# A change to a kernel

A Trainium2 kernel in Tile. Each change is traced through the code before it is run; then its result is given, and at the end why.

## The inputs

From the reference program:

~~~python
kernel_name = 'mk_gnn_preln_d4_gnn_r16_1c521f'
~~~

The reference program's inputs, by name, type and shape:

~~~text
x: float32 [3125, 256]
src: int32 [103125]
dst: int32 [103125]
edge_attr_18: float32 [103125, 18]
edge_attr_64: float32 [103125, 64]
edge_type_8: int32 [103125]
edge_weight: float32 [103125]
L0_gnn_Wqkv: float32 [256, 512]
L0_gnn_bqkv: float32 [512]
L0_gnn_Wk_rpe: float32 [18, 128]
L0_gnn_bk_rpe: float32 [128]
L0_gnn_Wq_rpe: float32 [18, 128]
L0_gnn_bq_rpe: float32 [128]
L1_gnn_Wq: float32 [256, 256]
L1_gnn_bq: float32 [256]
L1_gnn_Wk: float32 [256, 256]
L1_gnn_bk: float32 [256]
L1_gnn_Wv: float32 [256, 256]
L1_gnn_bv: float32 [256]
L1_gnn_We: float32 [64, 32]
L1_gnn_be: float32 [32]
L1_gnn_Wo: float32 [256, 256]
L1_gnn_bo: float32 [256]
L1_gnn_ln1_g: float32 [256]
L1_gnn_ln1_b: float32 [256]
L1_gnn_ln2_g: float32 [256]
L1_gnn_ln2_b: float32 [256]
L1_gnn_W1: float32 [256, 1024]
L1_gnn_b1: float32 [1024]
L1_gnn_W2: float32 [1024, 256]
L1_gnn_b2: float32 [256]
L1_gnn_alpha: float32 [1]
L1_gnn_beta: float32 [1]
L2_gnn_weight: float32 [8, 256, 256]
L2_gnn_gamma: float32 [256]
L2_gnn_beta: float32 [256]
L3_gnn_W: float32 [256, 256]
L3_gnn_attn_l: float32 [4, 64]
L3_gnn_attn_r: float32 [4, 64]
L3_gnn_bias: float32 [256]
~~~

## The kernel

This version passes the check below. Parts that the changes do not touch are left out, as marked.

~~~python
import numpy as np
import concourse.bacc as bacc
import concourse.bass as bass
import concourse.tile as tile
from concourse import mybir
from concourse.bass_utils import run_bass_kernel_spmd
F32 = mybir.dt.float32
F32R = mybir.dt.float32r
BF16 = mybir.dt.bfloat16
I32 = mybir.dt.int32
I16 = mybir.dt.int16
AF = mybir.ActivationFunctionType
OP = mybir.AluOpType
AX = mybir.AxisListType
PSUM = bass.MemoryType.PSUM
# ... lines 16 to 18 left out
CT = 34
CAP = 128 * CT
EP = E + CAP
# ... lines 22 to 24 left out
RW = 400
def run(steps):
    while True:
# ... lines 28 to 34 left out
    def add(self, steps, first=False):
        self.steps.insert(0 if first else len(self.steps), steps)
# ... lines 37 to 40 left out
class Gnn:
    def __init__(self, tc, I, O):
        self.tc, self.nc, self.I, self.O = tc, tc.nc, I, O
        self.behind = []
    def pool(self, name, bufs, space=None):
        return (self.tc.tile_pool(name=name, bufs=bufs, space=space) if space
                else self.tc.tile_pool(name=name, bufs=bufs))
    def rstd(self, pool, mv, P=NB, tag=""):
# ... lines 49 to 54 left out
        yield from self.pause(3)
# ... lines 56 to 58 left out
    def pause(self, n):
        for _ in range(n):
            yield
# ... lines 62 to 72 left out
    def transpose(self, pool, ps, x, name, gb=None, tag="tp"):
# ... lines 74 to 77 left out
        yield from self.pause(2)
        t = pool.tile([128, 2, NB], F32, name=name)
        if gb is None:
            nc.scalar.copy(t, p)
# ... lines 82 to 90 left out
    def split(self, hilo, x):
        nc = self.nc
        nc.scalar.copy(hilo[:, 0], x)
        nc.vector.tensor_sub(hilo[:, 1], x, hilo[:, 0].bitcast(F32))
    def split3(self, pool, parts, x, scale=1.0):
# ... lines 96 to 99 left out
        nc.scalar.copy(parts[:, 1], r)
# ... lines 101 to 111 left out
    def run(self, upto=4):
        tc, nc = self.tc, self.nc
        with self.pool("const", 1) as self.c, self.pool("dram", 1, DRAM) as self.d:
            self.constants()
            self.memory()
            with (self.pool("pa", 1) as a, self.pool("pw", 2) as w, self.pool("tl", 3) as l,
                  self.pool("pps", 1, PSUM) as ps, self.pool("pp", 2, PSUM) as pp):
# ... lines 119 to 193 left out
    def offset(self, row, b, eng=None):
        eng = eng or self.nc.sync
        if len(self.behind) > 1 and eng is self.nc.sync:
            with self.tc.issue_after(self.behind[-2].ins):
                return eng.value_load(row[0:1, b:b + 1], min_val=0, max_val=E)
        return eng.value_load(row[0:1, b:b + 1], min_val=0, max_val=E)
# ... lines 200 to 203 left out
    def prologue(self, a, w, ps):
        tc, nc, I = self.tc, self.nc, self.I
# ... lines 206 to 232 left out
        for b in range(B):
            eng = nc.sync if b % 2 else nc.scalar
            win = bass.ds(self.offset(self.rp_dst, b, eng), CAP)
# ... lines 236 to 248 left out
        G = 31
# ... lines 250 to 291 left out
        for k, rp, bd in ((1, self.rp_dst, self.BD), (2, self.rp_src, self.BS)):
            cn = a.tile([1, B], F32, name="cn%d" % k)
            nc.vector.tensor_sub(cn, rp[:, 1:], rp[:, :B])
            nc.vector.tensor_scalar(cn, cn, CAP + 0.5, 0.0, op0=OP.is_gt, op1=OP.add,
# ... lines 296 to 318 left out
        nc.sync.dma_start(self.SPAN.rearrange("b p k -> p b k"), sp)
        z = a.tile([128, RW], F32, name="z")
        nc.vector.memset(z, 0.0)
        for t in range(CT):
            nc.scalar.dma_start(self.R[E + t * 128:E + (t + 1) * 128], z)
        src, dst, rel = (meta[:, :, :, k] for k in range(3))
        dl = a.tile(sh, F32, name="dl")
        nc.vector.tensor_sub(dl, dst, self.iota_n[:, :B, None].to_broadcast(sh))
        bad = a.tile(sh, F32, name="bad")
        b2 = a.tile(sh, F32, name="b2")
        nc.vector.tensor_scalar(b2, dl, 0.0, None, op0=OP.is_lt)
        nc.vector.scalar_tensor_tensor(bad, dl, NB - 0.5, b2, op0=OP.is_gt, op1=OP.add)
        chi = a.tile(sh, I32, name="chi")
        nc.vector.tensor_scalar(chi, src, -62.0, 1.0 / NB, op0=OP.add, op1=OP.mult)
        chb = a.tile(sh, BF16, name="chb")
        nc.vector.tensor_copy(chb, chi)
        clo = a.tile(sh, F32, name="clo")
        nc.vector.scalar_tensor_tensor(clo, chi, -float(NB), src, op0=OP.mult, op1=OP.add)
        nc.vector.scalar_tensor_tensor(clo, bad, 1000.0, clo, op0=OP.mult, op1=OP.add)
        clb = a.tile(sh, BF16, name="clb")
        nc.vector.tensor_copy(clb, clo)
        nc.vector.tensor_scalar_mul(bad, bad, float(1 << 20))
        si = a.tile(sh, I32, name="si")
        nc.vector.tensor_copy(si, src)
        ix = a.tile(sh, I32, name="ix")
        nc.vector.scalar_tensor_tensor(ix, src, 8.0, rel, op0=OP.mult, op1=OP.add)
        for d, t in ((self.srcD, si), (self.ixD, ix), (self.ewD, ew), (self.dlD, dl), (self.hiD, chb),
                     (self.loD, clb), (self.badD, bad)):
            nc.sync.dma_start(d, t)
        for nm, t, r in (("r0", dl, self.DLR), ("r1", clo, self.LOR)):
            q = a.tile([CT, B, 128], BF16, name=nm)
            for b0 in range(0, B, 4):
                n = min(4, B - b0)
                p = ps.tile([CT, 4, 128], F32, name="pr")
                for i in range(n):
                    nc.tensor.transpose(p[:, i], t[:, b0 + i], self.ident)
                nc.scalar.copy(q[:, b0:b0 + n], p[:, :n])
            nc.sync.dma_start(r.rearrange("b t p -> t b p"), q)
    def l0_tables(self, a, l, pp):
        nc, I = self.nc, self.I
        w0 = a.tile([128, 2, 512], F32, name="w0")
        self.load_w(w0, I["L0_gnn_Wqkv"])
        b0 = a.tile([1, 512], F32, name="b0")
        nc.sync.dma_start(b0, I["L0_gnn_bqkv"].rearrange("(o n) -> o n", o=1))
        for b in range(B):
            sl = slice(b * NB, (b + 1) * NB)
            x = l.tile([NB, D], F32, name="x")
            nc.sync.dma_start(x, I["x"][sl])
            h = l.tile([NB, D], F32, name="h")
            run(self.norm(l, x, h, AF.Relu))
            hT = run(self.transpose(l, pp, h, "hT"))
            p = pp.tile([NB, 512], F32, name="p")
            nc.tensor.matmul(p, lhsT=self.ones[0:1, :NB], rhs=b0, start=True, stop=False)
            for k in range(2):
                nc.tensor.matmul(p, lhsT=hT[:, k], rhs=w0[:, k], start=False, stop=k == 1)
            kv2 = l.tile([NB, 2, 384], F32R, name="kv2")
            self.split(kv2, p[:, 128:])
            q3 = l.tile([NB, 3, 128], BF16, name="q3")
            self.split3(l, q3, p[:, :128], 8.0 ** -0.5)
            nc.sync.dma_start(self.T0kv[sl], kv2.bitcast(F32))
            nc.scalar.dma_start(self.T0q[sl], q3)
    def rows_of(self, pool, rows, b, t0, t1, name):
        r = pool.tile([NB, (t1 - t0) * 128], BF16, name=name)
        self.nc.sync.dma_start(r, bass.AP(tensor=rows.tensor, offset=rows.offset + (b * CT + t0) * 128,
                                          ap=[[0, NB], [1, (t1 - t0) * 128]]))
        return r
    def onehot_edges(self, eng, o, ids, t0, t1):
        n = t1 - t0
        eng.tensor_tensor(
            o, ids[:, t0:t1, None].to_broadcast([128, n, NB]),
            self.iota_f[:, None, :NB].to_broadcast([128, n, NB]), op=OP.is_equal)
        return o
    def onehot_act(self, pool, neg, t0, t1, name):
        nc = self.nc
        o = pool.tile([128, t1 - t0, NB], F32, name=name)
        for t in range(t0, t1):
            nc.scalar.activation(o[:, t - t0], self.iota_f[:, :NB], AF.Abs, bias=neg[:, t:t + 1])
        nc.scalar.activation(o, o, AF.Relu, bias=self.ones[:, 0:1], scale=-1.0)
        return o
    def l0_edges(self):
# ... lines 399 to 405 stand in the diff
            rp2 = c.tile([128, 2, 256], F32R, name="rp2")
            zr = c.tile([128, 512], F32, name="zr")
            nc.vector.memset(zr, 0.0)
            nc.vector.tensor_copy(rp2.rearrange("p k n -> p (k n)"), zr)
            nc.vector.tensor_copy(rp2[0:19, 0], rpe)
            nc.vector.tensor_copy(rp2[32:51, 0], rpe)
            nc.vector.tensor_sub(rp2[0:19, 1], rpe, rp2[0:19, 0].bitcast(F32))
            nc.vector.tensor_sub(rp2[32:51, 1], rpe, rp2[0:19, 0].bitcast(F32))
            eas = [c.tile([128, CAP], F32R, name="eas%d" % i) for i in range(2)]
# ... lines 415 to 426 stand in the diff
            mask = c.tile([128, 128], BF16, name="mask")
            nc.vector.tensor_scalar(mask, self.iota_f, self.iota_p, -2.0, op0=OP.is_le, op1=OP.mult)
            nit = c.tile([128, NB, CT], BF16, name="nit")
            nc.gpsimd.iota(nit, pattern=[[1, NB], [0, CT]], base=0, channel_multiplier=0,
                           allow_small_or_imprecise_dtypes=True)
            lo = self.keep(c, self.loD, BF16, "lo")
# ... lines 433 to 438 stand in the diff
                if b not in wins:
                    wins[b] = bass.ds(nc.sync.value_load(self.rp_dst[0:1, b:b + 1], min_val=0, max_val=E), CAP)
                if what == "ids":
                    ohls[b] = self.rows_of(c, self.LOR, b, 0, CT, "ohl")
                elif what == "features":
                    for k in range(2):
                        nc.sync.dma_start(eas[b % 2][32 * k:32 * k + 19].bitcast(F32), self.EAS[k][:, wins[b]])
                elif what == "nodes":
# ... lines 447 to 453 stand in the diff
                    h = slice(i * CAP // 2, (i + 1) * CAP // 2)
                    nc.vector.tensor_scalar(ohl[:, h], ohl[:, h], self.iota_p[:NB], None, op0=OP.is_equal)
                    yield
                oh = w.tile([128, B, CT], BF16, name="oh")
                nc.vector.tensor_tensor(oh, hi[:, b, None].to_broadcast([128, B, CT]), nit[:, :B], op=OP.is_equal)
                yield
                m2 = m2s[b] = c.tile([128, 2, CT, B], F32, name="m2")
                active.add(earlier(b, oh))
                ol = c.tile([128, NB, CT], BF16, name="ol")
                for i in range(5):
                    h = slice(i * B, (i + 1) * B)
                    nc.vector.tensor_tensor(ol[:, h], lo[:, b, None].to_broadcast([128, B, CT]), nit[:, h],
                                            op=OP.is_equal)
                    yield
                Xn = c.tile([NB, B, CT + 1], F32, name="Xn")
                for g in range(2):
                    p = ps1.tile([128, 17, B], F32, name="sm", bufs=2)
                    for u in range(17):
                        t = g * 17 + u
                        nc.tensor.matmul(p[:NB, u], lhsT=ol[:, :, t], rhs=oh[:, :, t], start=True, stop=True)
                        if u % 6 == 5:
                            yield
                    yield from self.pause(2)
                    nc.scalar.copy(Xn[:, :, 1 + g * 17:18 + g * 17].rearrange("p h t -> p t h"), p[:NB])
                nc.vector.tensor_copy(Xn[:, :, 0], Xs[b - 1][:, :, CT] if b else self.S0)
                yield
                X = Xs[b] = w.tile([NB, B, CT + 1], F32, name="X")
                f = "p h t -> p (h t)"
                nc.vector.tensor_tensor_scan(X.rearrange(f), keep[:NB].rearrange(f), Xn.rearrange(f), 0.0,
                                             op0=OP.mult, op1=OP.add)
                yield from self.pause(2)
                Xp = w.tile([NB, 2, B, CT + 1], BF16, name="Xs")
                nc.scalar.copy(Xp[:, 0], X)
                yield from self.pause(2)
                nc.vector.tensor_sub(Xp[:, 1], X, Xp[:, 0])
                yield from self.pause(2)
                for g in range(2):
                    p = ps1.tile([128, 17, B], F32, name="sm", bufs=2)
                    for u in range(17):
                        t = g * 17 + u
# ... lines 494 to 506 stand in the diff
                    nc.vector.reduce_sum(rk[:, k], m2[:, k], axis=AX.X)
                    yield
                nc.vector.tensor_add(rk[:, 0], rk[:, 0], rk[:, 1])
                yield
                poss[b] = w.tile([128, CT], I32, name="pos")
                nc.vector.tensor_add(poss[b], rk[:, 0], bad[:, b])
            def earlier(b, oh):
                ohl, m2 = ohls[b], m2s[b]
                last = None
                for t0 in range(0, CT, 4):
                    n = min(4, CT - t0)
                    p = ps1.tile([128, 4, 128], F32, name="eq")
                    for i in range(n):
                        o = ohl[:, (t0 + i) * 128:(t0 + i + 1) * 128]
                        nc.tensor.matmul(p[:, i], lhsT=o, rhs=o, start=True, stop=False)
                        nc.tensor.matmul(p[:, i], lhsT=self.identb, rhs=mask, start=False, stop=True)
                    if last:
                        nc.vector.tensor_mul(*last)
# ... lines 525 to 548 stand in the diff
                if g % 4 == 0:
                    n = min(8, CT - 2 * g) * 128
                    if part == 0:
                        hot[k] = self.rows_of(w3, self.DLR, b, 2 * g, 2 * g + n // 128, "ohr")
                    else:
                        oht = w3.tile([NB, n], F32R, name="oht")
                        nc.vector.tensor_scalar(oht, hot[k], self.iota_p[:NB], None, op0=OP.is_equal)
                        hot[k] = oht
            def project(k, u, part):
                b, g = divmod(k, G)
                if u == 0 and part == 0:
                    ps_[k] = ps.tile([128, 2, 512], F32, name="p")
                p, t = ps_[k], 2 * g + u
                if part == 0:
                    for h in range(2):
                        nc.tensor.matmul(p[:, u, 0:256], lhsT=eas[b % 2][:, t::CT], rhs=rp2[:, h], start=h == 0,
                                         stop=False, skip_group_check=True)
                else:
                    i = t % 8 * 128
                    for h in range(2):
                        nc.tensor.matmul(p[:, u, 128:512], lhsT=hot[k - g % 4][:, i:i + 128], rhs=kvs[b][:, h],
                                         start=False, stop=h == 1, skip_group_check=True)
            def row(k, part):
                if part == 0:
                    rows[k] = [rw.tile([128, 2, RW], F32, name="row")]
                    nc.scalar.copy(rows[k][0][:, :, 0:384], ps_[k][:, :, 128:512])
                elif part == 1:
                    rows[k].append(w.tile([128, 2, 128], F32, name="qk"))
                    nc.vector.tensor_mul(rows[k][1], ps_.pop(k)[:, :, 0:128], rows[k][0][:, :, 0:128])
                else:
                    nc.vector.reduce_sum(rows[k][0][:, :, 384:400],
                                         rows[k][1].rearrange("p t (h d) -> p t h d", h=16), axis=AX.X)
            def scatter(k, u):
                b, g = divmod(k, G)
                t = 2 * g + u
                i = nc.gpsimd.indirect_dma_start(
                    out=self.R, out_offset=bass.IndirectOffsetOnAxis(ap=poss[b][:, t:t + 1], axis=0),
                    in_=rows[k][0][:, u], in_offset=None, bounds_check=E - 1, oob_is_err=False)
                if k or u:
                    tc.declare_no_dep(i.ins, group="scatter", reason="the rows are distinct")
                tc.add_to_no_dep_group("scatter", i.ins)
            for what in ("ids", "more"):
                load(0, what)
            K = B * G
            k = -G
            while k < K:
                if k % G == 0 and k // G + 1 < B:
                    b = k // G + 1
                    load(b, "nodes")
                    load(b, "features")
                    active.add(places(b))
                    active.add(features(b))
                for i in range(3):
                    if i == 0:
                        if 0 <= k + 6 < K:
                            onehot(k + 6, 0)
                    if i == 1 and 0 <= k + 4 < K:
                        onehot(k + 4, 1)
# ... lines 607 to 614 stand in the diff
                k += 1
    def seg_masks(self, w, ps, ids, H):
        nc = self.nc
        d = w.tile([128, CT + 1], F32, name="d")
        nc.vector.memset(d[:, 0:CT + 1:CT], -BIG)
        dt = w.tile([128, CT - 1], F32, name="dt")
        nc.vector.tensor_tensor(dt, ids[:, 1:], ids[:, :-1], op=OP.not_equal)
        yield
        nc.vector.tensor_scalar_mul(d[:, 1:CT], dt, -BIG)
        yield
        nf = w.tile([128, H, CT], F32, name="nf")
        nc.scalar.copy(nf, d[:, None, 0:CT].to_broadcast([128, H, CT]))
        nb = w.tile([128, H, CT], F32, name="nb")
        nc.scalar.copy(nb, d[:, None, 1:CT + 1].to_broadcast([128, H, CT]))
        p = ps.tile([H, 2, 128], F32, name="sp")
        nc.tensor.transpose(p[:, 0], ids[:, 0:1].to_broadcast([128, H]), self.ident)
        nc.tensor.transpose(p[:, 1], ids[:, CT - 1:CT].to_broadcast([128, H]), self.ident)
        yield from self.pause(3)
        si = w.tile([H, 128, 2], F32, name="si")
        nc.scalar.copy(si, p.rearrange("h k p -> h p k"))
        si = si.rearrange("h p k -> h (p k)")
        yield from self.pause(3)
        e = w.tile([H, 257], F32, name="e")
        nc.vector.memset(e[:, 0:257:256], -BIG)
        et = w.tile([H, 255], F32, name="et")
        nc.vector.tensor_tensor(et, si[:, 1:], si[:, :-1], op=OP.not_equal)
        yield
        nc.vector.tensor_scalar_mul(e[:, 1:256], et, -BIG)
        return nf, nb, e
    def seg_shift(self, w, ps, sc, masks, H):
        nc = self.nc
        nf, nb, e = masks
        def scan(name, neg, x, back, shape):
            o = w.tile(shape, F32, name=name)
            f = "p a b -> p (a b)"
            of, nf_, xf = ((t.rearrange(f) if len(t.shape) == 3 else t) for t in (o, neg, x))
            if back:
                of, nf_, xf = of[:, ::-1], nf_[:, ::-1], xf[:, ::-1]
            nc.vector.tensor_tensor_scan(of, nf_, xf, -BIG, op0=OP.add, op1=OP.max)
            return o
        s3 = [128, H, CT]
        F = scan("F", nf, sc, False, s3)
        yield
        G = scan("G", nb, F, True, s3)
        yield
        p = ps.tile([H, 2, 128], F32, name="sp")
        nc.tensor.transpose(p[:, 0], G[:, :, 0], self.ident)
        nc.tensor.transpose(p[:, 1], G[:, :, CT - 1], self.ident)
        yield from self.pause(3)
        q = w.tile([H, 128, 2], F32, name="q2")
        nc.scalar.copy(q, p.rearrange("h k p -> h p k"))
        yield from self.pause(3)
        F2 = scan("F2", e[:, 0:256], q, False, [H, 256])
        yield
        G2 = scan("G2", e[:, 1:257], F2, True, [H, 256])
        yield
        g2 = G2.rearrange("h (p k) -> h k p", k=2)
        r = ps.tile([128, 2, H], F32, name="sp")
        for k in range(2):
            nc.tensor.transpose(r[:, k], g2[:, k], self.ident[:H, :H])
        yield from self.pause(3)
        nc.scalar.copy(G[:, :, 0:CT:CT - 1], r.rearrange("p k h -> p h k"))
        yield
        F = scan("F", nf, G, False, s3)
        yield
        G = scan("G", nb, F, True, s3)
        yield
        nc.vector.tensor_sub(sc, sc, G)
    def l0_attend(self):
        tc, nc, I = self.tc, self.nc, self.I
        GS = [(t, min(t + 4, CT)) for t in range(0, CT, 4)]
        OTHER = (4, 8)
        G, K = len(GS), B * len(GS)
        with (self.pool("a1", 1) as a1, self.pool("aw", 2) as w, self.pool("ao", 4) as ohp,
              self.pool("ak", 5) as kp, self.pool("av", 19) as vp, self.pool("as", 1) as sg, self.pool("af", 1) as f,
              self.pool("aq", 3, PSUM) as pq, self.pool("ap", 1, PSUM) as ps, tc.manual_schedule()):
            ic = a1.tile([NB, CT, 128], F32, name="ic")
            nc.gpsimd.iota(ic, pattern=[[1, CT], [CT, 128]], base=0, channel_multiplier=0,
                           allow_small_or_imprecise_dtypes=True)
            nmid = a1.tile([NB, B], F32, name="nmid")
            nc.vector.tensor_scalar_mul(nmid, self.mid, -1.0)
            blocks, ks, vs, hot, qs, ms, masks, active = {}, {}, {}, {}, {}, {}, {}, Active()
            def load(k):
                b, g = divmod(k, G)
                if g == 0:
                    v = nc.sync.value_load(self.rp_src[0:1, b:b + 1], min_val=0, max_val=E)
                    q = w.tile([NB, 3, 128], BF16, name="q", bufs=3)
                    nc.sync.dma_start(q, self.T0q[b * NB:(b + 1) * NB])
                    blocks[b] = [self.R[bass.ds(v, CAP)].rearrange("(p t) c -> p t c", p=128), q]
                win = blocks[b][0][:, GS[g][0]:GS[g][1]]
                n = GS[g][1] - GS[g][0]
                ks[k] = kp.tile([128, n, 128], F32, name="k")
                nc.sync.dma_start(ks[k], win[:, :, 0:128])
                vs[k] = vp.tile([128, n, 272], F32, name="v")
                nc.sync.dma_start(vs[k], win[:, :, 128:RW])
# ... lines 710 to 785 left out
                def add(g, u):
                    t = GS[g][0] + u
                    if t == 0:
                        agg.append(ps.tile([NB, 272], F32, name="agg"))
                    if t < GS[g][1]:
                        nc.tensor.matmul(agg[0], lhsT=ohs[g][:, u], rhs=vs[b * G + g][:, u], start=t == 0,
                                         stop=t == CT - 1)
# ... lines 793 to 805 left out
            while k < K or active.steps:
                if k == 0:
                    self.l1_weights(a1)
                if 0 <= k + 5 < K:
                    load(k + 5)
                for i in range(5):
                    if i == 0 and 0 <= k + 4 < K:
                        onehot(k + 4, 0)
                    if i == 1 and 0 <= k + 3 < K:
                        onehot(k + 3, 1)
                    if i < 4 and 0 <= k + 2 < K:
                        expand(k + 2, i)
                    if i == 2 and 0 <= k + 1 < K:
                        score(k + 1, 0)
                    if i == 3 and 0 <= k < K:
                        score(k, 1)
                    if i == 4:
                        if (k + 2) % G == G - 1 and 0 <= k + 2 < K:
                            active.add(before((k + 2) // G))
                        if 0 < k <= K:
# ... lines 826 to 833 left out
        nc, I = self.nc, self.I
# ... lines 835 to 840 left out
    def l0_finish(self, w, ps, agg, sl, x=None):
        nc, I = self.nc, self.I
# ... lines 843 to 864 left out
        yield from self.pause(2)
        gT = yield from self.transpose(w, ps, g, "gT", self.ln1)
        yield from self.pause(2)
        p = ps.tile([NB, 512], F32, name="fp")
        yield from self.project(p, gT, self.w1, 256, 768)
        yield from self.pause(3)
# ... lines 871 to 878 left out
        yield from self.pause(2)
# ... lines 880 to 885 left out
        nc.scalar.copy(q2[:, 0], y)
        yield from self.pause(2)
        nc.vector.tensor_sub(q2[:, 1], y, q2[:, 0].bitcast(F32))
        nc.sync.dma_start(self.T1q[sl], q2.bitcast(F32))
    def l1(self):
        tc, nc, I = self.tc, self.nc, self.I
# ... lines 892 to 894 left out
        G = CT // 2
        with (self.pool("b1", 1) as a1, self.pool("bw", 2) as w, self.pool("bo", 5) as ohp,
              self.pool("bf", 1) as f, self.pool("bs", 1) as sg,
              self.pool("bq", 3, PSUM) as pq, self.pool("bp", 1, PSUM) as ps, tc.manual_schedule()):
# ... lines 899 to 904 left out
            def load(b):
                ew = w.tile([128, CT], F32, name="ew", bufs=3)
                nc.sync.dma_start(ew, self.ewD[:, b])
                ids = w.tile([128, CT], F32, name="ids", bufs=3)
                nc.sync.dma_start(ids, self.dlD[:, b])
                q = w.tile([NB, 2, D], F32R, name="q")
                nc.sync.dma_start(q.bitcast(F32), self.T1q[b * NB:(b + 1) * NB])
                ep = w.tile([128, CT, 32], F32, name="ep")
                nc.sync.dma_start(ep, self.EPD[b])
                neg = w.tile([128, CT], F32, name="neg")
                sc = w.tile([128, 8, CT], F32, name="sc")
                blocks[b] = ew, ids, q, ep, neg, sc
# ... lines 917 to 938 left out
            def score(k, part):
                b, g = divmod(k, G)
                t0 = 2 * g
                ep, sc = blocks[b][3], blocks[b][5]
# ... lines 943 to 945 left out
                if part == 0:
                    nc.vector.tensor_add(k4, k4, ep[:, t0:t0 + 2, None].to_broadcast([128, 2, 8, 32]))
# ... lines 948 to 973 left out
                def add(g):
                    v, oh = vs.pop(g), ohs.pop(g)
                    for u in range(2):
                        nc.tensor.matmul(agg, lhsT=oh[:, u], rhs=v[:, u], start=g + u == 0, stop=g == G - 1 and u == 1)
# ... lines 978 to 988 left out
            def finish(agg, b):
                sl = slice(b * NB, (b + 1) * NB)
                yield from self.pause(2)
                x = yield from self.l1_finish(f, ps, agg, sl, min(WAIT, 1 + 8 * (B - 1 - b)))
                active.add(self.l2_table(f, ps, sl, x))
            K = B * G
            masks, active = {}, Active()
            k = -6
            while k < K or active.steps:
                if k == 0:
                    self.l1_finish_weights(a1)
                if k == -6:
                    load(0)
                elif (k + 10) % G == 0 and 0 < (k + 10) // G < B:
                    load((k + 10) // G)
                if 0 <= k + 6 < K and k % 2 == 0:
                    onehot(k + 6)
                for u in range(2):
                    if 0 <= k + 4 < K:
                        gather(k + 4, u)
                    if u == 0 and 0 <= k + 3 < K:
                        expand(k + 3)
                    if 0 <= k + 1 - u < K:
                        score(k + 1 - u, u)
                    active.advance()
                if 0 <= k - 1 < K:
# ... lines 1015 to 1022 left out
        nc, I = self.nc, self.I
# ... lines 1024 to 1042 left out
    def l1_finish(self, w, ps, agg, sl, wait=1):
# ... lines 1044 to 1053 left out
        yield from self.pause(wait)
# ... lines 1055 to 1062 left out
        yield from self.pause(4)
# ... lines 1064 to 1094 left out
        yield from self.pause(3)
# ... lines 1096 to 1103 left out
    def l2_table(self, w, ps, sl, x):
# ... lines 1105 to 1107 left out
        yield from self.pause(2)
# ... lines 1109 to 1111 left out
        for j in range(4):
# ... lines 1113 to 1116 left out
            yield from self.pause(2)
            y = w.tile([NB, 2, D], F32, name="y", bufs=2)
            nc.scalar.copy(y, p)
            nc.sync.dma_start(T2[sl, 2 * j:2 * j + 2], y)
    def l2(self):
        tc, nc, I = self.tc, self.nc, self.I
        with (self.pool("c1", 1) as a1, self.pool("cg", 24) as gp, self.pool("coh", 3) as ohp,
              self.pool("cw", 3) as w, self.pool("cp", 2, PSUM) as ps, self.pool("cq", 1, PSUM) as pq):
            ix = self.keep(a1, self.ixD, I32, "ix")
            dl = self.keep(a1, self.dlD, F32, "dl")
            for b in range(B):
# ... lines 1128 to 1139 left out
                nc.scalar.copy(s, agg)
                nc.sync.dma_start(self.AGG[sl], s)
            self.l2_finish(a1, w, ps, pq)
    def l2_finish(self, a1, w, ps, pq):
        nc, I = self.nc, self.I
# ... lines 1145 to 1168 left out
        for i in range(2):
# ... lines 1170 to 1173 left out
            nc.scalar.copy(sb[:, i], p)
        for b in range(B):
# ... lines 1176 to 1189 left out
            nc.scalar.copy(f[:, 0:D], p)
# ... lines 1191 to 1202 left out
    def l3(self):
        tc, nc, I = self.tc, self.nc, self.I
        with (self.pool("d1", 1) as a1, self.pool("dg", 3) as gp, self.pool("do", 4) as ohp,
              self.pool("dw", 2) as w, self.pool("dp", 2, PSUM) as ps):
# ... lines 1207 to 1256 left out
    def general(self):
        tc, nc, I = self.tc, self.nc, self.I
        with (self.pool("g1", 1) as c, self.pool("gw", 1) as w,
              self.pool("gp", 1, PSUM) as ps):
# ... lines 1261 to 1267 left out
        for H, dv, bounds, tile_, finish, weights in (
# ... lines 1269 to 1272 left out
            with (self.pool("g1", 1) as c, self.pool("gw", 1) as w, self.pool("gf", 1) as f,
                  self.pool("gp", 1, PSUM) as ps):
# ... lines 1275 to 1307 left out
            if not H:
                with self.pool("g1", 1) as c, self.pool("gw", 2) as w, self.pool("gp", 1, PSUM) as ps:
                    self.l2_finish(c, w, ps, ps)
    def g_setup(self, c):
# ... lines 1312 to 1314 left out
        self.We = c.tile([65, 32], F32, name="We")
        nc.sync.dma_start(self.We, self.I["We"])
# ... lines 1317 to 1341 left out
    def g_transpose(self, w, ps, x, K, dt, name):
        p = ps.tile([128, 128], F32, name="t")
        self.nc.tensor.transpose(p[:K], x, self.ident)
        t = w.tile([K, 128], dt, name=name)
        self.nc.scalar.copy(t, p[:K])
# ... lines 1347 to 1361 left out
    def g_l0_edges(self, w, ps, b, j, S):
# ... lines 1363 to 1401 left out
        row = w.tile([128, RW], F32, name="row")
        nc.scalar.copy(row[:, 0:256], a)
# ... lines 1404 to 1406 left out
        nc.vector.tensor_copy(qp, row[:, 0:128])
        nc.vector.tensor_add(row[:, 0:128], row[:, 128:256], kv[:, 0:128])
        nc.vector.tensor_copy(row[:, 128:384], kv[:, 128:384])
        nc.vector.tensor_mul(qp, qp, row[:, 0:128])
        nc.vector.reduce_sum(row[:, 384:400], qp.rearrange("p (h d) -> p h d", h=16), axis=AX.X)
        nc.gpsimd.indirect_dma_start(
            out=self.R, out_offset=bass.IndirectOffsetOnAxis(ap=pos[:, 0:1], axis=0),
            in_=row, in_offset=None, bounds_check=E - 1, oob_is_err=False)
    def g_l0_tile(self, w, ps, b, j):
# ... lines 1416 to 1430 left out
        nc.scalar.copy(oh, p[:, :NB])
# ... lines 1432 to 1443 left out
    def g_l1_tile(self, w, ps, b, j):
# ... lines 1445 to 1448 left out
        nc.sync.dma_start(ea, self.I["ea64"][:, bass.ds(j * 128, 128)])
        ew = w.tile([128, 1], F32, name="ew")
        nc.sync.dma_start(ew, self.I["ew"][bass.ds(j * 128, 128)].rearrange("(p o) -> p o", o=1))
        ep = ps.tile([128, 32], F32, name="a")
        nc.tensor.matmul(ep, lhsT=ea, rhs=self.We, start=True, stop=True)
# ... lines 1454 to 1456 left out
        nc.vector.tensor_add(k3, k3, ep[:, None].to_broadcast([128, 8, 32]))
# ... lines 1458 to 1496 left out
def host(inputs):
    a = {k: np.asarray(v) for k, v in inputs.items()}
    def edges(x, fill):
        return np.concatenate([x, np.full((CAP,) + x.shape[1:], fill, x.dtype)])
# ... lines 1501 to 1503 left out
    r = {"x": a["x"],
# ... lines 1505 to 1507 left out
         "ea18": cols(a["edge_attr_18"]), "ea64": cols(a["edge_attr_64"]),
# ... lines 1509 to 1511 left out
         "We": np.concatenate([a["L1_gnn_We"], a["L1_gnn_be"][None]])}
# ... lines 1513 to 1520 left out
    I = {k: nc.dram_tensor(k, v.shape, mybir.dt.from_np(v.dtype), kind="ExternalInput").ap()
         for k, v in arrays.items()}
# ... lines 1523 to 1526 left out
~~~

## The check

Each version is built for the chip and then run in the instruction-level simulator with its race detector on. The run must end, and the outputs must be finite and agree with the reference within bounds. A version can fail by a data race, a semaphore race, a deadlock, NaN or inf, wrong values, a read of memory that it has not written, or a refusal by the build. The simulator fills memory that was never written with NaN and refuses most reads of bytes that still belong to an earlier tile. Tile gives a tile its slot at its first write; tiles of one tag take their slots in the order in which the code first writes them, while other ready work may be reordered; a deadlock over slots is found when the kernel is built.

## Change 1, to the kernel above

~~~diff
--- before.py
+++ after.py
@@ -399,7 +399,7 @@
         tc, nc, I = self.tc, self.nc, self.I
         G = CT // 2
         with (self.pool("e0", 1) as c, self.pool("ew", 2) as w, self.pool("er", 3) as w3,
-              self.pool("erow", 6) as rw, self.pool("eps", 2, PSUM) as ps, self.pool("eps1", 1, PSUM) as ps1,
+              self.pool("erow", 9) as rw, self.pool("eps", 2, PSUM) as ps, self.pool("eps1", 1, PSUM) as ps1,
               tc.manual_schedule()):
             rpe = c.tile([19, 256], F32, name="rpe")
             nc.sync.dma_start(rpe, I["rpe"])
@@ -415,12 +415,9 @@
             for e in eas:
                 nc.vector.tensor_copy(e.rearrange("p (a n) -> p a n", n=256),
                                       zr[:, None, :256].to_broadcast([128, 17, 256]))
-            e64 = c.tile([128, CAP], F32, name="e64")
-            nc.gpsimd.memset(e64[64:128], 0.0)
-            We = c.tile([128, 4, 32], F32, name="We")
-            nc.vector.memset(We, 0.0)
-            for h in range(4):
-                nc.sync.dma_start(We[0:65, h], I["We"])
+            e64 = [c.tile([65, CAP], F32, name="e64%d" % i) for i in range(2)]
+            We = c.tile([65, 32], F32, name="We")
+            nc.sync.dma_start(We, I["We"])
             keep = c.tile([128, B, CT + 1], F32, name="keep")
             nc.vector.memset(keep, 1.0)
             nc.vector.memset(keep[:, :, 0], 0.0)
@@ -433,6 +430,7 @@
             hi = self.keep(c, self.hiD, BF16, "hi")
             bad = self.keep(c, self.badD, F32, "bad")
             kvs, ohls, poss, Xs, hot, ps_, rows, m2s, wins, active = {}, {}, {}, {}, {}, {}, {}, {}, {}, Active()
+            done = set()
             def load(b, what):
                 if b >= B:
                     return
@@ -447,7 +445,7 @@
                     kvs[b] = w.tile([NB, 2, 384], F32R, name="kv")
                     nc.sync.dma_start(kvs[b].bitcast(F32), self.T0kv[b * NB:(b + 1) * NB])
                 else:
-                    nc.sync.dma_start(e64[0:65], I["ea64"][:, wins[b]])
+                    nc.sync.dma_start(e64[b % 2], I["ea64"][:, wins[b]])
             def places(b):
                 ohl = ohls[b]
                 for i in range(2):
@@ -494,13 +492,15 @@
                         o = ohl[:, t * 128:(t + 1) * 128]
                         for k in range(2):
                             nc.tensor.matmul(p[:, u], lhsT=o, rhs=Xp[:, k, :, t], start=k == 0, stop=k == 1)
-                        if u % 4 == 3:
+                        if u % 3 == 2:
                             yield
                     yield from self.pause(1)
                     nc.vector.tensor_mul(m2[:, 1, g * 17:(g + 1) * 17], p,
                                          oh[:, :, g * 17:(g + 1) * 17].rearrange("p h t -> p t h"))
                     if g:
                         load(b + 1, "ids")
+                    yield
+                while b not in done:
                     yield
                 rk = w.tile([128, 2, CT], F32, name="rk")
                 for k in range(2):
@@ -525,24 +525,25 @@
                     yield
                     m = w3.tile([128, 4, 128], BF16, name="m")
                     nc.scalar.activation(m[:, :n], p[:, :n], AF.Relu)
-                    yield from self.pause(2)
+                    yield from self.pause(3)
                     q = ps1.tile([128, 17, B], F32, name="sm", bufs=2)
                     for i in range(n):
                         nc.tensor.matmul(q[:, i], lhsT=m[:, i], rhs=oh[:, :, t0 + i], start=True, stop=True)
                     last = (m2[:, 0, t0:t0 + n], q[:, :n], oh[:, :, t0:t0 + n].rearrange("p h t -> p t h"))
                 yield
                 nc.vector.tensor_mul(*last)
+                done.add(b)
             def features(b):
+                load(b + 1, "more")
                 ep = w.tile([128, CT, 32], F32, name="ep")
                 for t0 in range(0, CT, 4):
                     n = min(4, CT - t0)
-                    p = ps1.tile([128, 4, 128], F32, name="ep")
+                    p = ps1.tile([128, 4, 32], F32, name="ep")
                     for i in range(n):
-                        nc.tensor.matmul(p[:, i], lhsT=e64[:, t0 + i::CT], rhs=We, start=True, stop=True)
+                        nc.tensor.matmul(p[:, i], lhsT=e64[b % 2][:, t0 + i::CT], rhs=We, start=True, stop=True)
+                    yield from self.pause(3)
+                    nc.scalar.copy(ep[:, t0:t0 + n], p[:, :n])
                     yield from self.pause(2)
-                    nc.scalar.copy(ep[:, t0:t0 + n], p[:, :n, 0:32])
-                    yield from self.pause(2)
-                load(b + 1, "more")
                 nc.sync.dma_start(self.EPD[b], ep)
             def onehot(k, part):
                 b, g = divmod(k, G)
@@ -607,8 +608,8 @@
                     if 0 <= k + 2 < K:
                         for j in range(i * 4 // 3, (i + 1) * 4 // 3):
                             project(k + 2, j // 2, j % 2)
-                    if 0 <= k + 1 < K:
-                        row(k + 1, i)
+                    if 0 <= k + 1 - (i == 0) < K:
+                        row(k + 1 - (i == 0), (i + 2) % 3)
                     if 0 <= k and i < 2:
                         scatter(k, i)
                     active.advance()
~~~

### Trace

1. The hunks in order.
- Pool "erow" goes from 6 to 9 slots of `row` [128, 2, 400] F32.
- `e64` becomes two tiles [65, CAP]; `We` becomes [65, 32]; the memsets of `e64[64:128]` and `We` go.
- New set `done`.
- `load(b, "more")` writes `e64[b % 2]`.
- `places`: yield at `u % 3 == 2`, and a wait `while b not in done` before `rk`.
- `earlier`: `pause(3)`, and `done.add(b)` at the end.
- `features`: `load(b + 1, "more")` moves to the top, PSUM tile "ep" becomes [128, 4, 32], `lhsT=e64[b % 2]`, `pause(3)`.
- Main loop: `row(k + 1 - (i == 0), (i + 2) % 3)`.

2. The new `row` call by hand, at loop value k.
- i=0: `row(k, 2)`, the `reduce_sum` into columns 384:400.
- i=1: `row(k + 1, 0)`, the copy of 0:384.
- i=2: `row(k + 1, 1)`, the `qk` product.

First trip: at k=-1, i=0 has guard -1 and is skipped; i=1, 2 give `row(0,0)`, `row(0,1)`. At k=0, i=0, `row(0,2)` is traced before `scatter(0,0)` in the same pass, and `scatter(0,1)` follows at i=1. Middle: at k=100, `row(100,2)`, `scatter(100,0)`, `row(101,0)`, `scatter(100,1)`, `row(101,1)`. Last: at k=K-1, `row(K-1,2)` passes the guard and i=1, 2 are skipped. Could the scatter read columns 384:400 unwritten? The `row` call stands above `scatter(k, i)`, so the write is traced first and Tile orders the read after it. `ps_[k+1]` is complete, since `project(k + 2, ...)` covered j=0; 1; 2,3 one trip earlier. The tag "p" has 2 slots. At i=0 `project(k+2,0,0)` takes the slot of `ps_[k]`, last read in `row(k,1)` at trip k-1, i=2, so no slot cycle arises. `qk` of k is written at trip k-1 and read at trip k, i=0, before `qk` of k+1 is written at i=2; 2 slots suffice.

3. `e64` double buffer. `load(0, "more")` before the loop fills `e64[0]`. `features(0)` loads `e64[1]` at its top and reads `e64[0]`. `features(1)` loads block 2 into `e64[0]`; is `features(0)` still to read it? `features` takes 9 groups × (3+2) = 45 advances, with the last matmul at about advance 41. Blocks are added G = 17 trips apart, 51 advances, so every matmul of `features(b-1)` is traced before the overwriting DMA. The last block: `b >= B` returns. All 65 rows come from the DMA, which has the shape of the old `e64[0:65]`; `We` is fully loaded. The contraction is 65 partitions from partition 0 in both F32 operands. The old rows 65..127 were zero times zero, so values agree. Output `p[:, i]` has 32 columns, 128 B each, inside one bank, each with start and stop. The removed memsets carried only write-after-write order against these DMAs. PSUM banks: 4 ("p") + "sm" 2 + "eq" 1 + "ep" 1 = 8.

4. SBUF. B = 25, since 5·B = NB = 125. The change adds 17408 (second `e64`) + 3 × 3200 = 9600 and saves 384, about 26.6 KB per partition. Pool c: rpe 1024, rp2 2048, zr 2048, eas 34816, e64 34816, We 128, keep 3500, mask 256, nit 8500, lo 1700, hi 1700, bad 3400, ohl 8704, m2 6800, ol 8500, Xn 3500 = 121440. Pool w per slot: kv 3072, oh 1700, X 3500, Xs 3500, rk 272, pos 136, ep 4352, qk 1024 = 17556, ×2 = 35112. Pool w3: (1024 + 2048 + 4096) × 3 = 21504. rw: 28800. Sum 206856 B, about 202 KiB. The Trainium skill, "SBUF — State Buffer", gives about 208 KiB usable, 212992 B, which leaves about 6100 B for padding and the "const" pool. Printed names need at least ident 512, iota_f 512, identb 256, ones 500, small rows, and `mid`, `S0`. The definition of `constants()` is left out, so the total cannot be closed. The printed part fits, narrowly.

5. Timing of `places` in advances. Let a1 be the first advance of block b, at trip k0 = (b-1)·17, i=0. Yields: 2 (ohl) + 1 (oh), so `earlier` is added at a4. Then 5 (ol); first g loop 2 × (2+2) = 8; 1; 2+2+2 = 6; total 23. Second g loop: `u % 3 == 2` fires at u = 2, 5, 8, 11, 14, so 5 + 1 + 1 = 7 per g, total 37 (old: 35). `places` reaches the `while` at a38.

6. Timing of `earlier`. Each of 9 groups has 1 + 3 = 4 yields, 36, plus a final one, 37. It starts at a4 or a5, depending on `Active.advance`, whose lines are left out, so `done.add(b)` falls at a41 or a42. Without the wait `reduce_sum` on `m2[:, 0]` would be traced too early; `while b not in done` closes that. `places` resumes at a42 or a43, needs three more yields, and sets `poss[b]` by a46. `scatter(b·17, 0)` comes at advance 52, so `poss[b]` exists. Both generators finish before block b+1 begins at a52.

7. `ohl` has one slot, and `load(b + 1, "ids")` is traced at a37. Does `earlier` still read the old `ohl`? Group j issues its "eq" matmuls at s + 4j with s = 4 or 5; j = 8 gives a36 or a37. In the worst case both fall in a37, with the DMA traced first. The old tile's release then waits for the j=8 "eq" matmuls. These need the one "eq" slot, freed by the j=7 activation traced at about a34, which does not depend on this DMA. The DMA waits on TensorE work that does not wait on it, so no cycle forms.

8. Tag "sm", 2 slots, shared by `places` and `earlier`. A `q` is written at s + 4(j+1) and read one yield-free stretch later, in the same advance, by `tensor_mul(*last)` of the next group; only the last `q` waits one advance. A `places` tile lives from its first matmul to its reader: a9–a13, a13–a17, a24–a30, a31–a37. While it is open, several `q` tiles may be written, for example at a28/29 inside a24–a30 and at a32/33 and a36/37 inside a31–a37. Is a third slot needed? Each `q` is released by its own VectorE product before the next `q`, so the second slot is reused, and at most two are live. The last `q` (a40/41) overlaps no `places` tile. The single-slot `m2` of block b+1 is first written after a52, and its readers for b end by a45.

9. Weighing. The reordered `row`, the `e64` pair and the generator timings all close on printed lines. The riskiest new access is the `reduce_sum` over `m2[:, 0]`, closed by `while b not in done`; next is the DMA into `e64[b % 2]`, closed by 45 < 51 advances. The open risk is SBUF space: 206856 B plus an unprinted constant pool against about 212992 B, which would be a refusal at build. On the printed lines the forecast is a pass.

Verdict before the run: it passes the check (chance of passing: 62 in 100).

### Result

The version passed the check.

## Why change 1 passed

A near version read memory that it had not written, or went out of bounds:

~~~text
RuntimeError: Attempt to read data for sbuf tensor m2_4978 (id: 1045) accessed memory that's potentially conflicting with
  - j_184 (line 218, 
~~~

From that version to this one:

~~~diff
--- before.py
+++ after.py
@@ -431,4 +431,5 @@
             bad = self.keep(c, self.badD, F32, "bad")
             kvs, ohls, poss, Xs, hot, ps_, rows, m2s, wins, active = {}, {}, {}, {}, {}, {}, {}, {}, {}, Active()
+            done = set()
             def load(b, what):
                 if b >= B:
@@ -492,5 +493,5 @@
                         for k in range(2):
                             nc.tensor.matmul(p[:, u], lhsT=o, rhs=Xp[:, k, :, t], start=k == 0, stop=k == 1)
-                        if u % 4 == 3:
+                        if u % 3 == 2:
                             yield
                     yield from self.pause(1)
@@ -499,4 +500,6 @@
                     if g:
                         load(b + 1, "ids")
+                    yield
+                while b not in done:
                     yield
                 rk = w.tile([128, 2, CT], F32, name="rk")
@@ -530,4 +533,5 @@
                 yield
                 nc.vector.tensor_mul(*last)
+                done.add(b)
             def features(b):
                 load(b + 1, "more")
~~~

The weak place is `m2`: `places` writes `m2[:, 1]`, `earlier` writes `m2[:, 0]`, and `nc.vector.reduce_sum(rk[:, k], m2[:, k], axis=AX.X)` reads both. The rule comes from how this code is traced: a read is ordered after writes traced before it, so the interleaving of the two generators decides what the sum sees.

In the original kernel only timing protected it. With `pause(2)`, `earlier` traced its last `tensor_mul(*last)` at advance 32 or 33, and the sum came at advance 36. With `pause(3)` that product moves to advance 41 or 42. `while b not in done: yield` holds `places` until `done.add(b)`, which follows the last product.

The near version lacks that wait and has `u % 4 == 3`, so the sum is traced at advance 36. Edge tiles 32 and 33 of `m2[:, 0]` are then unwritten, and likely 28 to 31 too. This fits the message: a read of `m2_4978` in bytes still belonging to `j_184`. The message names no instruction, so the `reduce_sum` with k = 0 is the likely reader. `u % 3 == 2` alone moves the sum only to advance 38, still too early (not run). The simulator pass settles nothing about the chip.

The trace in hindsight. Step 6 decided it: `done.add(b)` at advance 41 or 42 against arrival at the `while` at 38. The counts of steps 2 to 8 recompute, including 206856 B.

One phrase in step 3 is false: the memsets "carried only write-after-write order against these DMAs". The old matmuls read rows 65 to 127 of `e64` and `We`, so they also waited on the memsets; the new operands stop at row 64.

Steps 6 and 7 rested on the left-out `Active.advance`, bounded both ways. Step 4 inferred B = 25 and lacked `constants()`; the pass settles that SBUF suffices and that no slot deadlock forms on `ohl` or "sm".

To carry over. When a change lengthens a pause in one of two interleaved generators that share a tile, count the advances to the producer's last write and to the consumer's first read, and look for an explicit wait that joins them.
